# A change to a kernel

A Trainium2 kernel in raw Bass. Each change is traced through the code before it is run; then its result is given, and at the end why.

## The inputs

From the reference program:

~~~python
kernel_name = 'mk_macaron_d1_jaxref_r8_f1ea65'
~~~

The reference program's inputs, by name, type and shape:

~~~text
L0_attn_x: float32 [16, 512, 128]
L0_attn_w_q: float32 [128, 1024]
L0_attn_w_k: float32 [128, 1024]
L0_attn_w_v: float32 [128, 1024]
L0_attn_w_proj: float32 [1024, 128]
L0_attn_b_proj: float32 [128]
L0_attn_ln_gamma: float32 [128]
L0_attn_ln_beta: float32 [128]
L0_ffn_w_gate: float32 [352, 128]
L0_ffn_w_up: float32 [352, 128]
L0_ffn_w_down: float32 [128, 352]
~~~

## The kernel

This version passes the check below. Parts that the changes do not touch are left out, as marked.

~~~python
from contextlib import ExitStack
import concourse.bass as bass
from concourse import mybir
F32 = mybir.dt.float32
F32R = mybir.dt.float32r
ALU = mybir.AluOpType
ACT = mybir.ActivationFunctionType
AX = mybir.AxisListType
B, S, D = 16, 512, 128
NH, HD = 16, 64
PAIRS = NH // 2
NP = B * PAIRS
FF = 352
T = S // 128
# ... lines 15 to 26 left out
    def sb(self, name, shape, dt=F32):
        return self.ctx.enter_context(self.nc.sbuf_tensor(name, shape, dt))
    def ps(self, name, shape):
        return self.ctx.enter_context(self.nc.psum_tensor(name, shape, F32))
    def sem(self, name):
        return self.ctx.enter_context(self.nc.semaphore(name))
# ... lines 33 to 36 left out
def there(n, count):
    return not isinstance(n, int) or 0 <= n < count
def wait(eng, sem, count):
    if not isinstance(count, int) or count > 0:
        eng.wait_ge(sem, count)
class FirstLayer:
# ... lines 43 to 47 left out
    turn_h, down, add = (10, 12, 14, 15), 16, 17
    mom, scale, apply, turn_xm, xf, y0, beta = 18, 19, 20, 21, 22, 22, 32
class LastLayer:
    lead = -1
    mom, scale, apply, gamma = 14, 16, 17, 18
# ... lines 53 to 56 left out
    turn_h, down, add = (49, 50, 51, 52), 54, 55
def batch_at(layer, slot, b, t):
    c = b + layer.lead - slot // 32
    return [c] if slot % 32 == t and 0 <= c < B else []
# ... lines 61 to 64 left out
def half(n):
    return slice(64 * n, 64 * n + 64)
def tiles(ap):
    return ap.rearrange("p (t d) -> p t d", t=T)
def each_tile(ap):
    return ap[:, :].rearrange("p (o d) -> p o d", o=1).broadcast_to([128, T, D])
class Norm:
# ... lines 72 to 85 left out
    def moments(self, nc, dve, c, src):
        v = nc.vector
        for t in range(T):
            ins = v.bn_stats(self.stats[:, t, :], src[:, t * D:(t + 1) * D])
        ins.then_inc(self.s_stats, 1)
        dve.wait_ge(self.s_stats, c + 1)
        v.scalar_tensor_tensor(self.mean[:, :], self.stats[:, :, 1], -1.0, self.stats[:, :, 4], ALU.mult, ALU.subtract)
        for t in range(T):
            ins = v.bn_aggr(self.mv[:, t, :], self.stats[:, t, :])
        ins.then_inc(self.s_mom, 1)
        dve.wait_ge(self.s_mom, c + 1)
        v.tensor_scalar(self.mean[:, :], self.mean[:, :], 0.5, None, ALU.mult)
        v.tensor_scalar(self.var[:, :], self.mv[:, :, 1], self.eps, None, ALU.add).then_inc(self.s_var, 1)
    def scales(self, nc, pool, neg_half, c):
        g = nc.gpsimd
        pool.wait_ge(self.s_var, c + 1)
        g.tensor_tensor(self.rstd[:, :], self.var[:, :], neg_half[:, 0:T], ALU.pow).then_inc(self.s_rstd, 1)
        pool.wait_ge(self.s_rstd, c + 1)
        g.tensor_tensor(self.off[:, :], self.mean[:, :], self.rstd[:, :], ALU.mult).then_inc(self.s_off, 1)
    def apply(self, nc, act, c, dst, src):
        act.wait_ge(self.s_off, c + 1)
        for t in range(T):
            ins = nc.scalar.activation(dst[:, t * D:(t + 1) * D], src[:, t * D:(t + 1) * D], ACT.Identity,
                                       scale=self.rstd[:, t:t + 1], bias=self.off[:, t:t + 1])
        ins.then_inc(self.s_out, 1)
class Quant:
    def __init__(self, mem, name, n):
        self.amax, self.scale, self.tie, self.inv = (
            mem.sb(f"{name}_{k}", [128, n]) for k in ("amax", "scale", "tie", "inv"))
# ... lines 115 to 122 left out
    def maxima(self, nc, dve, c, val, b):
# ... lines 124 to 127 left out
        v.tensor_scalar(self.scale[:, b], self.amax[:, b], -SIXTH, -1e-12, ALU.mult, ALU.min).then_inc(self.s_scales, 1)
        dve.wait_ge(self.s_scales, c + 1)
        v.reciprocal(self.inv[:, b], self.tie[:, b]).then_inc(self.s_inv, 1)
    def divide(self, nc, pool, c, val, b):
        pool.wait_ge(self.s_inv, c + 1)
        nc.gpsimd.tensor_tensor(blocks(val), blocks(val), per_block(self.inv[:, b], b.stop - b.start),
                                ALU.mult).then_inc(self.s_scaled, 1)
    def magics(self, nc, act, c, magic, val):
        act.wait_ge(self.s_scaled, c + 1)
        nc.scalar.activation(magic, val, ACT.Abs, scale=STEPS).then_inc(self.s_magic, 1)
    def round(self, nc, dve, c, magic, val):
        dve.wait_ge(self.s_magic, c + 1)
        nc.vector.scalar_tensor_tensor(val, magic, LEAST, val, ALU.max, ALU.add).then_inc(self.s_added, 1)
        dve.wait_ge(self.s_added, c + 1)
        nc.vector.scalar_tensor_tensor(val, magic, LEAST, val, ALU.max, ALU.subtract).then_inc(self.s_grid, 1)
    def rescale(self, nc, pool, c, val, b):
        pool.wait_ge(self.s_grid, c + 1)
        nc.gpsimd.tensor_tensor(blocks(val), blocks(val), per_block(self.scale[:, b], b.stop - b.start),
                                ALU.mult).then_inc(self.s_quant, 1)
class Ffn:
# ... lines 148 to 154 stand in the diff
        self.hqT = mem.sb(f"{name}hqT", [128, FT, S])
        self.pF = mem.ps(f"{name}pF", [128, S])
        self.qx = Quant(mem, f"{name}qx", T * XB)
        self.qh = Quant(mem, f"{name}qh", T * HB)
        self.s_xqT_ps = mem.sem(f"{name}s_xqT_ps")
        self.s_xqT = mem.sem(f"{name}s_xqT")
# ... lines 161 to 178 left out
    def pe_turn(self, dst, src):
        return self.nc.tensor.transpose(dst, src, self.ident[:, :])
    def pe_x(self, pe, c):
        pe.wait_ge(self.qx.s_quant, c + 1)
        for t in range(T):
            ins = self.pe_turn(self.pF[:, t * D:(t + 1) * D], self.xn[:, t * D:(t + 1) * D])
        ins.then_inc(self.s_xqT_ps, 1)
    def pe_gate(self, pe, c, k):
# ... lines 187 to 190 left out
        for n in range(2):
            ins = self.nc.tensor.matmul(self.bank(c, k)[half(n), 0:FF], self.xqT[:, k * 128 + 64 * n:k * 128 + 64 * n + 64],
                                        self.wguT[:, 0, 0:FF], start=True, stop=True)
        ins.then_inc(self.s_gate, 1)
    def pe_up(self, pe, c, k):
# ... lines 196 to 201 left out
        for n in range(2):
            ins = self.nc.tensor.matmul(self.bank(c, k)[half(n), 0:FF], self.xqT[:, k * 128 + 64 * n:k * 128 + 64 * n + 64],
                                        self.wguT[:, 1, 0:FF], start=True, stop=True)
        ins.then_inc(self.s_up, 1)
    def pe_h(self, pe, c, k):
# ... lines 207 to 212 left out
        row = self.row(k)
        for ch in range(FT):
            f0 = min(ch * 128, FF - 128)
            ins = self.nc.tensor.transpose(self.pF[:, ch * 128:(ch + 1) * 128], row[:, f0:f0 + 128], self.ident[:, :])
        ins.then_inc(self.s_hT_ps, 1)
    def pe_down(self, pe, c):
        pe.wait_ge(self.s_hT, 4 * c + 4)
        for t in range(T):
            for ch in range(FT):
                for n in range(2):
                    ins = self.nc.tensor.matmul(self.pF[half(n), t * D:(t + 1) * D],
                                                self.hqT[:, ch, t * 128 + 64 * n:t * 128 + 64 * n + 64],
                                                self.wdT[:, ch, :], start=ch == 0, stop=ch == FT - 1)
        ins.then_inc(self.s_down, 1)
    def act_x(self, act, c):
        act.wait_ge(self.s_xqT_ps, c + 1)
        self.nc.scalar.activation(self.xqT[:, :], self.pF[:, :], ACT.Copy).then_inc(self.s_xqT, 1)
    def act_tanh(self, act, c, k):
        act.wait_ge(self.s_gate, 4 * c + k + 1)
        self.nc.scalar.activation(self.row(k), self.bank(c, k)[:, 0:FF], ACT.Tanh, scale=0.5).then_inc(self.s_tanh, 1)
    def act_h(self, act, c, k):
        act.wait_ge(self.s_hT_ps, 4 * c + k + 1)
        self.nc.scalar.activation(self.hqT[:, :, k * 128:(k + 1) * 128],
                                  self.pF[:, 0:FP].rearrange("p (c k) -> p c k", c=FT), ACT.Copy).then_inc(self.s_hT, 1)
# ... lines 237 to 240 left out
    def dve_silu(self, dve, c, k):
        dve.wait_ge(self.s_tanh, 4 * c + k + 1)
        self.nc.vector.scalar_tensor_tensor(self.row(k), self.row(k), 1.0, self.bank(c, k)[:, 0:FF],
                                            ALU.add, ALU.mult).then_inc(self.s_silu, 1)
    def dve_h(self, dve, c, k):
        dve.wait_ge(self.s_up, 4 * c + k + 1)
        self.nc.vector.scalar_tensor_tensor(self.row(k), self.row(k), 0.5, self.bank(c, k)[:, 0:FF],
                                            ALU.mult, ALU.mult).then_inc(self.s_h, 1)
# ... lines 249 to 265 left out
def make_program(nc, x_in, w_q, w_k, w_v, w_proj, b_proj, gamma_in, beta_in, w_gate, w_up, w_down, out):
    v, a, g, pe_ = nc.vector, nc.scalar, nc.gpsimd, nc.tensor
    x_g = x_in.rearrange("b (t p) d -> b p t d", p=128)
    out_g = out.rearrange("b (t p) d -> b p t d", p=128)
    KT = S // 128
    GP = 4
    ROUNDS = KT * (NP // GP)
    SCALE = float(HD) ** -0.5
    NW = FT * FP
    def steps(eng, body):
# ... lines 276 to 290 stand in the diff
        neg_half = m.sb("neg_half", [128, T])
        gamma = m.sb("gamma", [128, D])
        beta = m.sb("beta", [128, D])
# ... lines 294 to 300 stand in the diff
        sel = m.sb("sel", [128, 2, 128], F32R)
        xin = m.sb("xin", [128, T * D])
# ... lines 303 to 318 stand in the diff
        REC = m.sb("REC", [128, 4, 4])
        RC = m.sb("RC", [128, 2, 4, 4], F32R)
        RROW = m.sb("RROW", [128, S], F32R)
        nmax = [m.sb(f"nmax{i}", [128, 2, KT], F32R) for i in range(2)]
        pS = m.ps("pS", [128, 2, S])
        pX = m.ps("pX", [128, 2, S])
        pO = m.ps("pO", [128, S])
        pM = m.ps("pM", [128, S])
        F = Ffn(nc, m, "F", ident, wguT, wdT, 0)
        L = Ffn(nc, m, "L", ident, wguT, wdT, 1)
        F.spare, F.alone = (F.pF, pO, pM, pS[:, 0, :]), 0
        L.spare, L.alone = (L.pF, pO, pM, pS[:, 0, :]), B - 1
        norm_x = Norm(m, "nx", 1e-5)
        norm_x1 = Norm(m, "nx1", 1e-5)
        norm_y = Norm(m, "ny", 1e-6)
        norm_x2 = Norm(m, "nx2", 1e-5)
        s_ident = m.sem("s_ident")
        s_const = m.sem("s_const")
# ... lines 337 to 342 stand in the diff
        s_one = m.sem("s_one")
        s_zero = m.sem("s_zero")
        s_ones = m.sem("s_ones")
        s_x = m.sem("s_x")
        s_x1 = m.sem("s_x1")
# ... lines 348 to 360 stand in the diff
        s_va = m.sem("s_va")
        s_qlo = m.sem("s_qlo")
        s_klo = m.sem("s_klo")
        s_xs = m.sem("s_xs")
        s_max = m.sem("s_max")
        s_sh = m.sem("s_sh")
# ... lines 367 to 370 left out
        s_ot = m.sem("s_ot")
        s_l = m.sem("s_l")
        s_lrow = m.sem("s_lrow")
        s_lc = m.sem("s_lc")
        s_rec = m.sem("s_rec")
        s_rhi = m.sem("s_rhi")
        s_rlo = m.sem("s_rlo")
        s_rrow = m.sem("s_rrow")
        s_rb = m.sem("s_rb")
# ... lines 380 to 385 stand in the diff
                wraw = L.h[:, 0:NW].rearrange("p (k f) -> p k f", k=3)
                sp.dma_start(tiles(xin[:, :]), x_g[0]).then_inc(s_x, 16)
                sp.wait_ge(s_pad, 1)
                for k, w in enumerate((w_gate, w_up)):
                    sp.dma_start(wraw[:, k, 0:256].rearrange("p (t d) -> p t d", t=2),
                                 w[0:256, :].rearrange("(t p) d -> p t d", p=128)).then_inc(s_wraw, 16)
# ... lines 392 to 399 stand in the diff
                sp.wait_ge(s_ones, 5)
                def body(b, p, bpar):
                    i = PAIRS * b + p
                    new = 1 - p % 2
                    if p % 2 == 1 and there(i - 2, NP):
                        sp.wait_ge(s_rlo, i // 2)
                        for j in range(4):
                            for hl in range(2):
                                r = 4 * hl + j
                                sp.dma_start(RROW[r:r + 1, :].bitcast(F32), RC[:, hl, j, :].bitcast(F32)).then_inc(s_rrow, 16)
                    if there(i + 1, NP):
                        sp.wait_ge(s_max, 4 * (i + 2))
                        for hd in range(2):
                            sp.dma_start(SH[new][64 * hd:64 * hd + 1, :].bitcast(F32),
                                         nmax[new][:, hd, :].bitcast(F32)).then_inc(s_sh, 16)
                    if p == 4 and there(b + 2, B) and there(b + 1, B):
                        sp.wait_ge(s_x1, b + 2)
                        sp.dma_start(tiles(xin[:, :]), x_g[b + 2]).then_inc(s_x, 16)
                    if p == 6 and there(b - 2, B):
                        sp.wait_ge(s_res, b - 1)
                        sp.dma_start(out_g[b - 2], tiles(X2[b % 2][:, :])).then_inc(s_out, 16)
                    if p % 2 == 0 and there(i - 1, NP):
                        sp.wait_ge(s_lrow, i // 2)
                        for j in range(4):
                            sp.dma_start(LC[:, j, :], LROW[32 * j:32 * j + 1, :]).then_inc(s_lc, 16)
                steps(sp, body)
                sp.wait_ge(s_out, 16 * B)
            @block.gpsimd
            def _(pool):
                g.memset(L.h[:, 0:NW], 0.0).then_inc(s_pad, 1)
# ... lines 430 to 434 left out
                g.memset(ones[:, :], 1.0).then_inc(s_one, 1)
                pool.wait_ge(s_one, 1)
# ... lines 437 to 442 left out
                def first_ffn(b, t):
                    for c, k in parts_at(FirstLayer, FirstLayer.divide_h, b, t):
                        F.pool_divide_h(pool, c, k)
                    for c, k in parts_at(FirstLayer, FirstLayer.rescale_h, b, t):
                        F.pool_rescale_h(pool, c, k)
                    for c in batch_at(FirstLayer, FirstLayer.scale, b, t):
                        norm_x1.scales(nc, pool, neg_half, c)
# ... lines 450 to 456 stand in the diff
                                        ALU.add).then_inc(s_x1b, 1)
                    for c in batch_at(FirstLayer, FirstLayer.scale_x, b, t):
                        if c > 0:
                            norm_x.scales(nc, pool, neg_half, c)
                    for c in batch_at(FirstLayer, FirstLayer.divide_x, b, t):
                        if c > 0:
                            F.pool_divide_x(pool, c)
                    for c in batch_at(FirstLayer, FirstLayer.rescale_x, b, t):
                        if c > 0:
                            F.pool_rescale_x(pool, c)
                def last_ffn(b, t):
                    for c, k in parts_at(LastLayer, LastLayer.divide_h, b, t):
                        L.pool_divide_h(pool, c, k)
                    for c, k in parts_at(LastLayer, LastLayer.rescale_h, b, t):
                        L.pool_rescale_h(pool, c, k)
                    for c in batch_at(LastLayer, LastLayer.scale, b, t):
                        norm_y.scales(nc, pool, neg_half, c)
# ... lines 474 to 483 stand in the diff
                        L.pool_divide_x(pool, c)
                    for c in batch_at(LastLayer, LastLayer.rescale_x, b, t):
                        L.pool_rescale_x(pool, c)
                def body(b, p, bpar):
                    i = PAIRS * b + p
                    par = p % 2
                    for s in range(KT):
                        if s == 0 and p % 2 == 1 and there(i - 2, NP):
                            pool.wait_ge(s_rec, i // 2)
                            wait(pool, s_rrow, 128 * (i // 2 - 1))
                            g.tensor_tensor(RC[:, 0, :, :], REC[:, :, :],
                                            ones[:, 0:16].rearrange("p (h t) -> p h t", h=4), ALU.mult).then_inc(s_rhi, 1)
                            pool.wait_ge(s_rhi, i // 2)
                            g.tensor_tensor(RC[:, 1, :, :], REC[:, :, :], RC[:, 0, :, :].bitcast(F32),
                                            ALU.subtract).then_inc(s_rlo, 1)
                        first_ffn(b, 4 * p + s)
                        last_ffn(b, 4 * p + s)
                        if s == 1 and there(i, NP):
                            pool.wait_ge(s_exp, 4 * i + 2)
                            wait(pool, s_l, (i - 3) // 2 + 1)
                            for hd in range(2):
                                ins = g.tensor_tensor(ES[i % 3][:, hd, :], E[0][:, hd, :], E[1][:, hd, :], ALU.add)
                            ins.then_inc(s_add, 1)
                        if s > 1 and there(i, NP):
                            pool.wait_ge(s_exp, 4 * i + s + 1)
                            pool.wait_ge(s_add, 3 * i + s - 1)
                            for hd in range(2):
                                ins = g.tensor_tensor(ES[i % 3][:, hd, :], ES[i % 3][:, hd, :], E[s][:, hd, :], ALU.add)
                            ins.then_inc(s_add, 1)
                steps(pool, body)
            @block.scalar
            def _(act):
# ... lines 516 to 518 left out
                for k in range(3):
                    act.wait_ge(s_wT_ps, k + 1)
                    src = (pO, pM, pX[:, 0, :])[k]
                    dst = wguT[:, k, :] if k < 2 else wdT[:, :, :].rearrange("p t d -> p (t d)")
                    a.activation(dst, src[:, 0:FP], ACT.Copy, scale=1.0 if k < 2 else 0.5).then_inc(s_wT, 1)
                def first_ffn_psum(b, t):
                    for c in batch_at(FirstLayer, FirstLayer.turn_x + 1, b, t):
                        F.act_x(act, c)
                    for c, k in parts_behind(FirstLayer, FirstLayer.gate, b, t):
                        F.act_tanh(act, c, k)
                    for c, k in parts_behind(FirstLayer, FirstLayer.turn_h, b, t):
# ... lines 530 to 536 stand in the diff
                    for c, k in parts_behind(LastLayer, LastLayer.gate, b, t):
                        L.act_tanh(act, c, k)
                    for c, k in parts_behind(LastLayer, LastLayer.turn_h, b, t):
                        L.act_h(act, c, k)
# ... lines 541 to 549 stand in the diff
                    for c in batch_at(FirstLayer, FirstLayer.magic_x, b, t):
                        if c > 0:
                            F.act_magic_x(act, c)
                def last_ffn(b, t):
# ... lines 554 to 560 stand in the diff
                        L.act_magic_x(act, c)
                def body(b, p, bpar):
                    i = PAIRS * b + p
                    for s in range(KT):
                        t = 4 * p + s
                        first_ffn_psum(b, t)
                        last_ffn_psum(b, t)
                        if there(i, NP):
                            act.wait_ge(s_scores, 4 * i + s + 1)
                            wait(act, s_pv, 4 * i - 3 + s)
                            wait(act, s_add, 3 * i - 2 + max(s - 1, 0))
# ... lines 572 to 591 stand in the diff
                        last_ffn(b, t)
                steps(act, body)
            @block.vector
            def _(dve):
                for i in range(2):
                    v.memset(SH[i][:, :].bitcast(F32), 0.0)
                v.memset(RROW[:, :].bitcast(F32), 0.0)
                v.memset(onesr[:, :].bitcast(F32), 1.0).then_inc(s_ones, 1)
# ... lines 600 to 602 left out
                for j in range(2):
                    for hd in range(2):
                        r = 2 * j + hd
                        v.tensor_tensor(sel[0:8, j, half(hd)], ident[0:8, r:r + 1].broadcast_to([8, 64]),
                                        ident[0:8, 4 + r:5 + r].broadcast_to([8, 64]), ALU.add).then_inc(s_ones, 1)
# ... lines 608 to 615 left out
                def maxima(x, px, t):
                    if there(x, NP):
                        dve.wait_ge(s_xs, 4 * x + t + 1)
                        if t == 0:
                            wait(dve, s_sh, 32 * (x - 1))
                        v.tensor_reduce(nmax[px % 2][:, :, t:t + 1], pX[:, :, :], AX.X, ALU.max,
                                        negate=True).then_inc(s_max, 1)
                def first_ffn_psum(b, t):
# ... lines 624 to 627 left out
                    for c in batch_at(FirstLayer, FirstLayer.add, b, t):
                        dve.wait_ge(F.s_down, c + 1)
                        v.tensor_tensor(X1[c % 3][:, :], F.pF[:, :], xin[:, :], ALU.add).then_inc(s_x1, 1)
                def last_ffn_psum(b, t):
                    for c, k in parts_behind(LastLayer, LastLayer.gate, b, t):
                        L.dve_silu(dve, c, k)
                    for c, k in parts_behind(LastLayer, LastLayer.up, b, t):
                        L.dve_h(dve, c, k)
                    for c in batch_at(LastLayer, LastLayer.add, b, t):
# ... lines 637 to 642 stand in the diff
                        F.dve_round_h(dve, c, k)
                    for c in batch_at(FirstLayer, FirstLayer.mom, b, t):
                        dve.wait_ge(s_x1, c + 1)
                        norm_x1.moments(nc, dve, c, X1[c % 3])
                    for c in batch_at(FirstLayer, FirstLayer.mom_x, b, t):
                        if c > 0:
# ... lines 649 to 657 left out
                def last_ffn(b, t):
                    for c, k in parts_at(LastLayer, LastLayer.max_h, b, t):
                        L.dve_max_h(dve, c, k)
                    for c, k in parts_at(LastLayer, LastLayer.round_h, b, t):
                        L.dve_round_h(dve, c, k)
                    for c in batch_at(LastLayer, LastLayer.mom, b, t):
                        dve.wait_ge(s_yacc, PAIRS // 2 * (c + 1))
                        norm_y.moments(nc, dve, c, Yacc[c % 2])
# ... lines 666 to 676 stand in the diff
                    for c in batch_at(LastLayer, LastLayer.max_x, b, t):
                        dve.wait_ge(norm_x2.s_out, c + 1)
                        L.dve_max_x(dve, c)
                    for c in batch_at(LastLayer, LastLayer.round_x, b, t):
                        L.dve_round_x(dve, c)
                def body(b, p, bpar):
                    i = PAIRS * b + p
                    par = p % 2
                    for s in range(KT):
                        t = 4 * p + s
                        if s == 0 and p % 2 == 1 and there(i - 2, NP):
                            dve.wait_ge(s_lc, 64 * (i // 2))
                            v.reciprocal(REC[:, :, :], LC[:, :, :]).then_inc(s_rec, 1)
# ... lines 690 to 709 stand in the diff
                            dve.wait_ge(s_proj, (i - 3) // 2)
                            dve.wait_ge(s_y0, bo + 1)
                            wait(dve, s_yacc, (i - 5) // 2)
                            v.tensor_tensor(Yacc[yp][:, :], pX[:, 0, :], Yacc[yp][:, :], ALU.add).then_inc(s_yacc, 1)
                        first_ffn(b, t)
# ... lines 715 to 717 left out
            def _(pe):
                pe.wait_ge(s_ident, 3)
                pe.wait_ge(L.qh.s_quant, 1)
                for k in range(3):
                    dst = (pO, pM, pX[:, 0, :])[k]
# ... lines 723 to 732 stand in the diff
                    if kt == 0:
                        pe.wait_ge(s_qlo, i + 1)
# ... lines 735 to 741 stand in the diff
                            ins = pe_.matmul(pS[:, hd, :], lhs, qq[half(hd), :], start=n == 0, stop=n == 3)
                    ins.then_inc(s_scores, 1)
                def for_maxima(x, px, t):
                    if there(x, NP):
                        if t == 0:
# ... lines 747 to 753 stand in the diff
                        ins.then_inc(s_xs, 1)
                def times_v(i, p, kt):
                    if there(i, NP):
                        of, j = (p // GP) % 2, p % GP
                        if j == 0:
# ... lines 759 to 764 stand in the diff
                            ins = pe_.matmul(pO[half(hd), :], VA[of][:, kt, j * 128 + 64 * hd:j * 128 + 64 * hd + 64],
                                             E[kt][:, hd, :], start=kt == 0, stop=kt == KT - 1)
                        ins.then_inc(s_pv, 1)
# ... lines 768 to 774 stand in the diff
                            ins = pe_.matmul(pM[r:r + 32, :], ones[:, 0:32], ES[(i - 2 + j) % 3][:, hd, :], start=True, stop=True)
                    ins.then_inc(s_l, 1)
                def project(i, p):
                    po = (p - 5) % PAIRS
                    pe.wait_ge(s_norm, i - 3)
                    pe.wait_ge(s_max, 4 * min(i + 2, NP))
                    wait(pe, s_yacc, (i - 5) // 2)
                    for t in range(T):
                        for j in range(2):
                            for n in range(2):
                                ins = pe_.matmul(pX[half(n), 0, t * 128:(t + 1) * 128],
                                                 ON[j][:, t * 128 + 64 * n:t * 128 + 64 * n + 64], wp[:, po + j, :],
                                                 start=j == 0, stop=j == 1)
# ... lines 788 to 794 stand in the diff
                            pe.wait_ge(s_wT, 3)
                        F.pe_gate(pe, c, k)
                    for c, k in parts_at(FirstLayer, FirstLayer.up, b, t):
                        F.pe_up(pe, c, k)
                    for c, k in parts_at(FirstLayer, FirstLayer.turn_h, b, t):
                        F.pe_h(pe, c, k)
                    for c in batch_at(FirstLayer, FirstLayer.down, b, t):
                        F.pe_down(pe, c)
                    for c in batch_at(FirstLayer, FirstLayer.turn_xm, b, t):
# ... lines 804 to 810 stand in the diff
                        wait(pe, s_res, c)
                        L.pe_x(pe, c)
                    for c, k in parts_at(LastLayer, LastLayer.gate, b, t):
                        L.pe_gate(pe, c, k)
                    for c, k in parts_at(LastLayer, LastLayer.up, b, t):
                        L.pe_up(pe, c, k)
                    for c, k in parts_at(LastLayer, LastLayer.turn_h, b, t):
                        L.pe_h(pe, c, k)
                    for c in batch_at(LastLayer, LastLayer.down, b, t):
# ... lines 820 to 857 stand in the diff
                            project(i, p)
# ... lines 859 to 876 stand in the diff
        "L0_attn_ln_gamma", "L0_attn_ln_beta", "L0_ffn_w_gate", "L0_ffn_w_up", "L0_ffn_w_down"]
def kernel(**inputs):
    import numpy as _np
    import concourse.bacc as _bacc
    from concourse import mybir as _mybir
# ... lines 882 to 892 left out
~~~

## The check

Each version is built for the chip and then run in the instruction-level simulator with its race detector on. The run must end, and the outputs must be finite and agree with the reference within bounds. A version can fail by a data race, a semaphore race, a deadlock, NaN or inf, wrong values, a read of memory that it has not written, or a refusal by the build. The simulator fills memory that was never written with NaN and refuses most reads of bytes that still belong to an earlier tile.

## Change 1, to the kernel above

~~~diff
--- before.py
+++ after.py
@@ -148,7 +148,6 @@
     def __init__(self, nc, mem, name, ident, wguT, wdT, w0):
         self.nc, self.ident, self.wguT, self.wdT, self.w0 = nc, ident, wguT, wdT, w0
         self.xn = mem.sb(f"{name}xn", [128, T * D])
-        self.xm = mem.sb(f"{name}xm", [128, T * D])
         self.xqT = mem.sb(f"{name}xqT", [128, S])
         self.h = mem.sb(f"{name}h", [128, T * FF])
         self.mag = mem.sb(f"{name}mag", [128, T * FF])
@@ -276,15 +275,14 @@
         for b in range(-2, B + 2):
             for p in range(PAIRS):
                 body(b, p, b % 2)
+    def v_place(r):
+        c, k = r // 8, r % 8
+        p, s = ((-2, 0), (-1, 0), (0, 0), (0, 3), (1, 0), (2, 0), (3, 0), (4, 0))[k]
+        return PAIRS * c + p, 3 if c == 0 and k < 2 else s
     def rounds_at(i, s):
-        if s == 2:
-            return {-1: (0,), 0: (2,)}.get(i, ())
-        if s == 3:
-            return (1,) if i == -1 else (i + 3,) if 0 <= i < ROUNDS - 3 else ()
-        return ()
-    def round_place(i, p, bpar, r):
-        k = r if r < 4 else p + 3
-        return k % 4, (k // 4) % 2, (bpar if k < 8 else 1 - bpar) if k >= 3 else 0
+        return [r for r in range(max(i - 8, 0), min(i + 9, ROUNDS)) if v_place(r) == (i, s)]
+    def rounds_until(i, s):
+        return sum(v_place(r) <= (i, s) for r in range(ROUNDS))
     with ExitStack() as scope:
         m = Mem(nc, scope)
         ident = m.sb("ident", [128, 128])
@@ -294,7 +292,8 @@
         bproj = m.sb("bproj", [128, D])
         wguT = m.sb("wguT", [128, 2, FP])
         wdT = m.sb("wdT", [128, FT, D])
-        w_raw = m.sb("w_raw", [128, 3, NH * HD])
+        wv = m.sb("wv", [128, NH * HD])
+        W = [m.sb(f"W{k}", [128, 2, NH * HD], F32R) for k in ("hi", "lo")]
         wp = m.sb("wp", [128, PAIRS, D])
         ones = m.sb("ones", [128, 128])
         onesr = m.sb("onesr", [128, 128], F32R)
@@ -303,16 +302,17 @@
         X1 = [m.sb(f"X1{i}", [128, T * D]) for i in range(3)]
         Yacc = [m.sb(f"Yacc{i}", [128, T * D]) for i in range(2)]
         X2 = [m.sb(f"X2{i}", [128, T * D]) for i in range(2)]
-        xf = [m.sb(f"xf{i}", [128, S]) for i in range(2)]
-        QH = [m.sb(f"QH{i}", [128, S], F32R) for i in range(4)]
-        QL = [m.sb(f"QL{i}", [128, S], F32R) for i in range(4)]
-        KH = [m.sb(f"KH{i}", [128, S], F32R) for i in range(4)]
-        KL = [m.sb(f"KL{i}", [128, S], F32R) for i in range(4)]
+        xf = m.sb("xf", [128, S])
+        xs = [m.sb(f"xs{k}", [128, S], F32R) for k in ("hi", "lo")]
+        QH = [m.sb(f"QH{i}", [128, S], F32R) for i in range(3)]
+        QL = [m.sb(f"QL{i}", [128, S], F32R) for i in range(3)]
+        KH = [m.sb(f"KH{i}", [128, S], F32R) for i in range(3)]
+        KL = [m.sb(f"KL{i}", [128, S], F32R) for i in range(3)]
         SH = [m.sb(f"SH{i}", [128, S], F32R) for i in range(2)]
         VA = [m.sb(f"VA{i}", [128, KT, S]) for i in range(2)]
         E = [m.sb(f"E{kt}", [128, 2, S]) for kt in range(KT)]
         ES = [m.sb(f"ES{i}", [128, 2, S]) for i in range(3)]
-        OT = [m.sb(f"OT{i}", [128, S]) for i in range(4)]
+        OT = [m.sb(f"OT{i}", [128, S]) for i in range(3)]
         ON = [m.sb(f"ON{i}", [128, S]) for i in range(2)]
         LROW = m.sb("LROW", [128, S])
         LC = m.sb("LC", [128, 4, 4])
@@ -337,6 +337,8 @@
         s_wraw = m.sem("s_wraw")
         s_raw = m.sem("s_raw")
         s_pad = m.sem("s_pad")
+        s_whi = m.sem("s_whi")
+        s_wlo = m.sem("s_wlo")
         s_wT_ps = m.sem("s_wT_ps")
         s_wT = m.sem("s_wT")
         s_wp = m.sem("s_wp")
@@ -348,13 +350,13 @@
         s_x1b = m.sem("s_x1b")
         s_xmT_ps = m.sem("s_xmT_ps")
         s_xf = m.sem("s_xf")
+        s_xlo = m.sem("s_xlo")
         s_y0 = m.sem("s_y0")
         s_gam = m.sem("s_gam")
         s_x2 = m.sem("s_x2")
         s_res = m.sem("s_res")
         s_out = m.sem("s_out")
-        s_q = m.sem("s_q")
-        s_k = m.sem("s_k")
+        s_qk = m.sem("s_qk")
         s_v = m.sem("s_v")
         s_qhi = m.sem("s_qhi")
         s_khi = m.sem("s_khi")
@@ -380,6 +382,7 @@
         s_norm = m.sem("s_norm")
         s_proj = m.sem("s_proj")
         s_yacc = m.sem("s_yacc")
+        raw = [E[k][:, :, :].rearrange("p h n -> p (h n)") for k in range(2)]
         with nc.Block() as block:
             @block.sync
             def _(sp):
@@ -392,8 +395,8 @@
                     sp.dma_start(wraw[0:FF - 256, k, 256:384], w[256:FF, :]).then_inc(s_wraw, 16)
                 sp.dma_start(wraw[:, 2, 0:256], w_down[:, 0:256]).then_inc(s_wraw, 16)
                 sp.dma_start(wraw[:, 2, 256 + FP - FF:FP], w_down[:, 256:FF]).then_inc(s_wraw, 16)
-                for k, w in enumerate((w_q, w_k, w_v)):
-                    sp.dma_start(w_raw[:, k, :], w).then_inc(s_raw, 16)
+                for dst, w in ((raw[0], w_q), (raw[1], w_k), (wv[:, :], w_v)):
+                    sp.dma_start(dst, w).then_inc(s_raw, 16)
                 sp.dma_start(wp[:, :, :], w_proj.rearrange("(j p) d -> p j d", p=128)).then_inc(s_wp, 16)
                 for dst, src in ((gamma, gamma_in), (beta, beta_in), (bproj, b_proj)):
                     sp.dma_start(dst[:, :], src.rearrange("(a d) -> a d", a=1).broadcast_to([128, D])).then_inc(s_const, 16)
@@ -450,7 +453,7 @@
                     for c in batch_at(FirstLayer, FirstLayer.y0, b, t):
                         pool.wait_ge(norm_x1.s_out, c + 1)
                         wait(pool, norm_y.s_out, c - 1)
-                        g.tensor_tensor(tiles(Yacc[c % 2][:, :]), tiles(F.xm[:, :]), each_tile(bproj),
+                        g.tensor_tensor(tiles(Yacc[c % 2][:, :]), tiles(F.xn[:, :]), each_tile(bproj),
                                         ALU.add).then_inc(s_y0, 1)
                     for c in batch_at(FirstLayer, FirstLayer.beta, b, t):
                         g.tensor_tensor(tiles(X1[c % 3][:, :]), tiles(X1[c % 3][:, :]), each_tile(beta),
@@ -474,10 +477,10 @@
                     for c in batch_at(LastLayer, LastLayer.gamma, b, t):
                         if c < B - 1:
                             pool.wait_ge(norm_y.s_out, c + 1)
-                            g.tensor_tensor(tiles(L.xm[:, :]), tiles(L.xm[:, :]), each_tile(gamma), ALU.mult).then_inc(s_gam, 1)
+                            g.tensor_tensor(tiles(L.xn[:, :]), tiles(L.xn[:, :]), each_tile(gamma), ALU.mult).then_inc(s_gam, 1)
                             pool.wait_ge(s_gam, c + 1)
                             wait(pool, s_out, 16 * (c - 1))
-                            g.tensor_tensor(X2[c % 2][:, :], L.xm[:, :], X1[c % 3][:, :], ALU.add).then_inc(s_x2, 1)
+                            g.tensor_tensor(X2[c % 2][:, :], L.xn[:, :], X1[c % 3][:, :], ALU.add).then_inc(s_x2, 1)
                     for c in batch_at(LastLayer, LastLayer.scale_x, b, t):
                         norm_x2.scales(nc, pool, neg_half, c)
                     for c in batch_at(LastLayer, LastLayer.divide_x, b, t):
@@ -530,7 +533,8 @@
                         F.act_h(act, c, k)
                     for c in batch_at(FirstLayer, FirstLayer.xf, b, t):
                         act.wait_ge(s_xmT_ps, c + 1)
-                        a.activation(xf[c % 2][:, :], F.pF[:, :], ACT.Copy).then_inc(s_xf, 1)
+                        a.activation(xs[0][:, :], F.pF[:, :], ACT.Copy)
+                        a.activation(xf[:, :], F.pF[:, :], ACT.Copy).then_inc(s_xf, 1)
                 def last_ffn_psum(b, t):
                     for c in batch_at(LastLayer, LastLayer.turn_x + 1, b, t):
                         L.act_x(act, c)
@@ -541,9 +545,14 @@
                 def first_ffn(b, t):
                     for c, k in parts_at(FirstLayer, FirstLayer.magic_h, b, t):
                         F.act_magic_h(act, c, k)
+                    for c in batch_at(FirstLayer, FirstLayer.down, b, t):
+                        if c == 0:
+                            act.wait_ge(s_raw, 48)
+                            for k in range(2):
+                                a.activation(W[0][:, k, :], raw[k], ACT.Copy).then_inc(s_whi, 1)
                     for c in batch_at(FirstLayer, FirstLayer.apply, b, t):
                         wait(act, s_y0, c)
-                        norm_x1.apply(nc, act, c, F.xm, X1[c % 3])
+                        norm_x1.apply(nc, act, c, F.xn, X1[c % 3])
                     for c in batch_at(FirstLayer, FirstLayer.apply_x, b, t):
                         if c > 0:
                             norm_x.apply(nc, act, c, F.xn, xin)
@@ -554,7 +563,7 @@
                     for c, k in parts_at(LastLayer, LastLayer.magic_h, b, t):
                         L.act_magic_h(act, c, k)
                     for c in batch_at(LastLayer, LastLayer.apply, b, t):
-                        norm_y.apply(nc, act, c, L.xm, Yacc[c % 2])
+                        norm_y.apply(nc, act, c, L.xn, Yacc[c % 2])
                     for c in batch_at(LastLayer, LastLayer.apply_x, b, t):
                         norm_x2.apply(nc, act, c, L.xn, X2[c % 2])
                     for c in batch_at(LastLayer, LastLayer.magic_x, b, t):
@@ -572,20 +581,18 @@
                             a.activation(E[s][:, :, :], pS[:, :, :], ACT.Exp).then_inc(s_exp, 1)
                         if s == 0 and there(i - 1, NP):
                             act.wait_ge(s_pv, 4 * i)
-                            wait(act, s_norm, i - 4)
-                            a.activation(OT[(p - 1) % 4][:, :], pO[:, :], ACT.Copy).then_inc(s_ot, 1)
-                        if s == 0 and there(i + 2, NP):
-                            act.wait_ge(s_q, i + 3)
-                            a.activation(QH[(p + 2) % 4][:, :], pM[:, :], ACT.Copy, scale=SCALE).then_inc(s_qhi, 1)
+                            wait(act, s_norm, i - 3)
+                            a.activation(OT[(i - 1) % 3][:, :], pO[:, :], ACT.Copy).then_inc(s_ot, 1)
                         if s == 1 and there(i + 2, NP):
-                            act.wait_ge(s_k, i + 3)
-                            a.activation(KH[(p + 2) % 4][:, :], pM[:, :], ACT.Copy).then_inc(s_khi, 1)
+                            act.wait_ge(s_qk, i + 3)
+                            a.activation(QH[(i + 2) % 3][:, :], pM[:, :], ACT.Copy, scale=SCALE).then_inc(s_qhi, 1)
+                            a.activation(KH[(i + 2) % 3][:, :], pO[:, :], ACT.Copy).then_inc(s_khi, 1)
                         if s == 2 and p % 2 == 0 and there(i - 1, NP):
                             act.wait_ge(s_l, i // 2)
                             wait(act, s_lc, 64 * (i // 2 - 1))
                             a.activation(LROW[:, :], pM[:, :], ACT.Copy).then_inc(s_lrow, 1)
                         for r in rounds_at(i, s):
-                            kt, of, _ = round_place(i, p, bpar, r)
+                            kt, of = r % 4, (r // 4) % 2
                             act.wait_ge(s_v, r + 1)
                             a.activation(VA[of][:, kt, :], pM[:, :], ACT.Copy).then_inc(s_va, 1)
                         first_ffn(b, t)
@@ -637,6 +644,14 @@
                         dve.wait_ge(L.s_down, c + 1)
                         v.tensor_tensor(X2[c % 2][:, :], L.pF[:, :], X2[c % 2][:, :], ALU.add).then_inc(s_res, 1)
                 def first_ffn(b, t):
+                    for c in batch_at(FirstLayer, FirstLayer.xf, b, t):
+                        dve.wait_ge(s_xf, c + 1)
+                        v.tensor_tensor(xs[1][:, :], F.pF[:, :], xs[0][:, :].bitcast(F32), ALU.subtract).then_inc(s_xlo, 1)
+                    for c in batch_at(FirstLayer, FirstLayer.down, b, t):
+                        if c == 0:
+                            for k in range(2):
+                                dve.wait_ge(s_whi, k + 1)
+                                v.tensor_tensor(W[1][:, k, :], raw[k], W[0][:, k, :].bitcast(F32), ALU.subtract).then_inc(s_wlo, 1)
                     for c, k in parts_at(FirstLayer, FirstLayer.max_h, b, t):
                         F.dve_max_h(dve, c, k)
                     for c, k in parts_at(FirstLayer, FirstLayer.round_h, b, t):
@@ -666,11 +681,11 @@
                     for c in batch_at(LastLayer, LastLayer.gamma, b, t):
                         if c == B - 1:
                             dve.wait_ge(norm_y.s_out, c + 1)
-                            v.tensor_tensor(tiles(L.xm[:, :]), tiles(L.xm[:, :]), each_tile(gamma), ALU.mult).then_inc(s_gam, 1)
+                            v.tensor_tensor(tiles(L.xn[:, :]), tiles(L.xn[:, :]), each_tile(gamma), ALU.mult).then_inc(s_gam, 1)
                             dve.wait_ge(s_gam, c + 1)
                             dve.wait_ge(s_x1b, c + 1)
                             wait(dve, s_out, 16 * (c - 1))
-                            v.tensor_tensor(X2[c % 2][:, :], L.xm[:, :], X1[c % 3][:, :], ALU.add).then_inc(s_x2, 1)
+                            v.tensor_tensor(X2[c % 2][:, :], L.xn[:, :], X1[c % 3][:, :], ALU.add).then_inc(s_x2, 1)
                     for c in batch_at(LastLayer, LastLayer.mom_x, b, t):
                         dve.wait_ge(s_x2, c + 1)
                         norm_x2.moments(nc, dve, c, X2[c % 2])
@@ -690,20 +705,19 @@
                         if s == 3 and there(i - 3, NP):
                             dve.wait_ge(s_rb, i - 2)
                             wait(dve, s_proj, (i - 3) // 2)
-                            v.tensor_tensor(ON[(p - 3) % 2][:, :], OT[(p - 3) % 4][:, :], pM[:, :], ALU.mult).then_inc(s_norm, 1)
+                            v.tensor_tensor(ON[(p - 3) % 2][:, :], OT[(i - 3) % 3][:, :], pM[:, :], ALU.mult).then_inc(s_norm, 1)
                         first_ffn_psum(b, t)
                         last_ffn_psum(b, t)
                         if s < 2:
                             maxima(i + 1, p + 1, s + 2)
                         else:
                             maxima(i + 2, p, s - 2)
-                        if s == 0 and there(i + 2, NP):
+                        if s == 1 and there(i + 2, NP):
                             dve.wait_ge(s_qhi, i + 3)
-                            v.scalar_tensor_tensor(QL[(p + 2) % 4][:, :], pM[:, :], SCALE, QH[(p + 2) % 4][:, :].bitcast(F32),
+                            v.scalar_tensor_tensor(QL[(i + 2) % 3][:, :], pM[:, :], SCALE, QH[(i + 2) % 3][:, :].bitcast(F32),
                                                    ALU.mult, ALU.subtract).then_inc(s_qlo, 1)
-                        if s == 1 and there(i + 2, NP):
                             dve.wait_ge(s_khi, i + 3)
-                            v.scalar_tensor_tensor(KL[(p + 2) % 4][:, :], pM[:, :], 1.0, KH[(p + 2) % 4][:, :].bitcast(F32),
+                            v.scalar_tensor_tensor(KL[(i + 2) % 3][:, :], pO[:, :], 1.0, KH[(i + 2) % 3][:, :].bitcast(F32),
                                                    ALU.mult, ALU.subtract).then_inc(s_klo, 1)
                         if s == 1 and p % 2 == 1 and there(i - 4, NP):
                             bo, yp = (b, bpar) if p >= 4 else (b - 1, 1 - bpar)
@@ -723,10 +737,14 @@
                     for ch in range(FT):
                         ins = F.pe_turn(dst[:, ch * 128:(ch + 1) * 128], L.h[:, k * FP + ch * 128:k * FP + (ch + 1) * 128])
                     ins.then_inc(s_wT_ps, 1)
-                def per_head(k, p, x):
-                    for hd in range(2):
-                        ins = pe_.matmul(pM[half(hd), :], w_raw[:, k, p * 128 + 64 * hd:p * 128 + 64 * hd + 64], x,
-                                         start=True, stop=True)
+                def query_key(p):
+                    cols = slice(p * 128, p * 128 + 128)
+                    for turn in range(2):
+                        for n, (w, x) in enumerate(((0, 0), (0, 1), (1, 0))):
+                            for side in range(2):
+                                k = (side + turn) % 2
+                                ins = pe_.matmul((pM, pO)[k][:, :], W[w][half(side), k, cols], xs[x][half(side), :],
+                                                 start=turn == 0 and n == 0, stop=turn == 1 and n == 2)
                     return ins
                 def scores(i, p, kt):
                     cols = slice(kt * 128, kt * 128 + 128)
@@ -735,7 +753,7 @@
                         pe.wait_ge(s_klo, i + 1)
                         pe.wait_ge(s_sh, 32 * (i + 1))
                     wait(pe, s_exp, 4 * i + kt)
-                    f = p % 4
+                    f = i % 3
                     for n, (kk, qq) in enumerate(((KH[f], QH[f]), (KH[f], QL[f]), (KL[f], QH[f]), (onesr, SH[p % 2]))):
                         for hd in range(2):
                             lhs = kk[half(hd), :] if n == 3 else kk[half(hd), cols]
@@ -747,7 +765,7 @@
                             pe.wait_ge(s_khi, x + 1)
                             wait(pe, s_yacc, (x - 5) // 2)
                         wait(pe, s_max, 4 * x + t)
-                        f = px % 4
+                        f = x % 3
                         for hd in range(2):
                             ins = pe_.matmul(pX[:, hd, :], QH[f][half(hd), :].rearrange("p (q t) -> p t q", t=KT)[:, t, :], KH[f][half(hd), :],
                                              start=True, stop=True)
@@ -759,6 +777,7 @@
                             pe.wait_ge(s_va, i + kt + 1)
                         if kt == 0:
                             wait(pe, s_ot, i)
+                            pe.wait_ge(s_klo, min(i + 3, NP))
                         if not there(i + 1, NP):
                             pe.wait_ge(s_exp, 4 * i + kt + 1)
                         for hd in range(2):
@@ -768,7 +787,7 @@
                 def row_sums(i):
                     pe.wait_ge(s_add, 3 * i)
                     wait(pe, s_norm, min(i - 3, NP))
-                    pe.wait_ge(s_klo, min(i + 3, NP))
+                    pe.wait_ge(s_qlo, min(i + 3, NP))
                     for j in range(2):
                         for hd in range(2):
                             r = 32 * (2 * j + hd)
@@ -788,7 +807,7 @@
                     ins.then_inc(s_proj, 1)
                 def first_ffn(b, t):
                     for c in batch_at(FirstLayer, FirstLayer.turn_x, b, t):
-                        wait(pe, s_xf, c)
+                        wait(pe, s_xlo, c)
                         F.pe_x(pe, c)
                     for c, k in parts_at(FirstLayer, FirstLayer.gate, b, t):
                         if c == 0 and k == 0:
@@ -804,7 +823,7 @@
                         pe.wait_ge(norm_x1.s_out, c + 1)
                         pe.wait_ge(s_x1, c + 1)
                         for n in range(T):
-                            ins = F.pe_turn(F.pF[:, n * D:(n + 1) * D], F.xm[:, n * D:(n + 1) * D])
+                            ins = F.pe_turn(F.pF[:, n * D:(n + 1) * D], F.xn[:, n * D:(n + 1) * D])
                         ins.then_inc(s_xmT_ps, 1)
                 def last_ffn(b, t):
                     for c in batch_at(LastLayer, LastLayer.turn_x, b, t):
@@ -820,38 +839,37 @@
                         L.pe_down(pe, c)
                 def body(b, p, bpar):
                     i = PAIRS * b + p
-                    x = xf[bpar if p + 2 < PAIRS else 1 - bpar][:, :]
-                    p2 = (p + 2) % PAIRS
                     for s in range(KT):
                         if there(i, NP):
                             scores(i, p, s)
                         if s == 3 and there(i - 3, NP):
                             pe.wait_ge(s_rrow, 128 * ((i - 1) // 2))
                             pe.wait_ge(s_lrow, min(i, NP) // 2)
-                            pe.wait_ge(s_klo, min(i + 3, NP))
+                            pe.wait_ge(s_qlo, min(i + 3, NP))
                             wait(pe, s_norm, i - 3)
                             pe_.matmul(pM[:, :], sel[0:64, (i - 3) % 2, :], RROW[0:64, :], start=True, stop=True).then_inc(s_rb, 1)
                         if s < 2:
                             for_maxima(i + 1, p + 1, s + 2)
                         else:
                             for_maxima(i + 2, p + 2, s - 2)
-                        if s == 0:
-                            times_v(i - 1, (p - 1) % PAIRS, KT - 1)
-                        else:
-                            times_v(i, p, s - 1)
-                        if s == 0 and there(i + 2, NP):
+                        if s == 1 and there(i + 2, NP):
                             if p == 6:
-                                pe.wait_ge(s_xf, b + 2)
+                                pe.wait_ge(s_xlo, b + 2)
                             if i == -2:
-                                pe.wait_ge(s_raw, 48)
+                                pe.wait_ge(s_wlo, 2)
                                 pe.wait_ge(s_wp, 16)
                                 pe.wait_ge(s_ones, 5)
                                 pe.wait_ge(s_one, 1)
-                            wait(pe, s_va, min(i + 3, ROUNDS) if i > 0 else 2 if i == 0 else 0)
-                            per_head(0, p2, x).then_inc(s_q, 1)
-                        if s == 1 and there(i + 2, NP):
-                            pe.wait_ge(s_qlo, i + 3)
-                            per_head(1, p2, x).then_inc(s_k, 1)
+                            wait(pe, s_va, rounds_until(i, 0))
+                            wait(pe, s_ot, i)
+                            query_key((p + 2) % PAIRS).then_inc(s_qk, 1)
+                        if s == 0:
+                            times_v(i - 1, (p - 1) % PAIRS, KT - 1)
+                        if s == 2:
+                            times_v(i, p, 0)
+                            times_v(i, p, 1)
+                        if s == 3:
+                            times_v(i, p, 2)
                         first_ffn(b, 4 * p + s)
                         last_ffn(b, 4 * p + s)
                         if s == 1 and p % 2 == 1 and there(i - 4, NP):
@@ -859,18 +877,17 @@
                         if s == 2 and p % 2 == 0 and there(i - 1, NP):
                             row_sums(i)
                         for r in rounds_at(i, s):
-                            kt, of, xb = round_place(i, p, bpar, r)
-                            pe.wait_ge(s_klo, min(i + 3, NP))
+                            kt, of = r % 4, (r // 4) % 2
                             wait(pe, s_va, r)
-                            if there(i - 3, NP):
-                                pe.wait_ge(s_norm, i - 2)
-                            elif i == 2:
+                            pe.wait_ge(s_qlo, i + 3 if s == 3 else i + 2)
+                            wait(pe, s_norm, i - 2 if s == 3 else i - 3)
+                            if i == 3:
                                 pe.wait_ge(s_lrow, 1)
-                            if p == 5:
+                            if p == 6:
                                 pe.wait_ge(s_xf, b + 2)
                             for n in range(2):
-                                ins = pe_.matmul(pM[half(n), :], xf[xb][:, kt * 128 + 64 * n:kt * 128 + 64 * n + 64],
-                                                 w_raw[:, 2, of * S:of * S + S], start=True, stop=True)
+                                ins = pe_.matmul(pM[half(n), :], xf[:, kt * 128 + 64 * n:kt * 128 + 64 * n + 64],
+                                                 wv[:, of * S:of * S + S], start=True, stop=True)
                             ins.then_inc(s_v, 1)
                 steps(pe, body)
 _INS = ["L0_attn_x", "L0_attn_w_q", "L0_attn_w_k", "L0_attn_w_v", "L0_attn_w_proj", "L0_attn_b_proj",
~~~

### Trace

**1. Hunks in order.**
- `Ffn` loses `xm`.
- `v_place`, `rounds_at` and `rounds_until` replace the V schedule.
- `w_raw` becomes `wv` plus `W` hi/lo. `xf` becomes single and `xs` hi/lo is new. QH/QL/KH/KL and OT go from 4 to 3.
- Semaphores: `s_whi`, `s_wlo`, `s_xlo`, `s_qk` are added; `s_q`, `s_k` removed.
- `raw` views `E[0]`, `E[1]`; SP loads w_q and w_k there, w_v into `wv`.
- Pool: y0 reads `F.xn`; gamma and the X2 add use `L.xn`.
- ACT: `xs[0]` and `xf` copies from pF, W hi copies, OT/QH/KH index `% 3`, KH from pO.
- DVE: xs lo, W lo, last gamma on `L.xn`, QL from pM and KL from pO at s=1.
- PE: `query_key` into pM and pO, `f = i % 3`, `times_v` moved, waits changed, V rounds re-placed.

**2. Space and operands.** Bytes per partition removed: xm 4096, w_raw 12288, xf 2048, Q/K 8192, OT 2048, total 28672. Added: wv 4096, W 16384, xs 4096, total 24576. Usage falls by 4096. A `raw[k]` view has 2*512 = 1024 columns, equal to NH*HD. Both `query_key` operands are F32R, and each subtract takes at most one PSUM input.

**3. V placement.** Rounds 0..7 land at (-2,3), (-1,3), (0,0), (0,3), (1,0), (2,0), (3,0), (4,0); round 8 at (6,0), 11 at (8,3), 127 at (124,0). The order is monotone. The `rounds_at` window from i-8 to i+8 holds every r, since r lies between i and i+3. Readers: `times_v(0,0)` at (0,2) needs s_va 1, kt=2 at (0,3) needs 3, kt=3 at (1,0) needs 4. For i=8, kt=3 runs at (9,0), after round 11. VA[0] is rewritten from (6,0), and its last reader `times_v(3,3)` was at (4,0). Round 12 at (9,0) overwrites VA[1] after `times_v(7,3)` at (8,0). No slot clashes.

**4. Is `xf` or `xs` overwritten early?** `p == 6` waiting for `s_xlo >= b+2` fits batch b+1 being turned at slot 21 and copied at slot 22, at (5,1) and (5,2). The last V round of batch b is at p=4. The last `query_key` of batch b is at (5,1), before `first_ffn` issues `turn_xm` in the same PE step. ACT waits `s_xmT_ps`, and TensorE matmuls complete in order. DVE reads `xs[0]` after `s_xf`, carried by the later of two ACT instructions on a strict FIFO. `wait(pe, s_xlo, c)` in turn_x protects pF from both readers. These lifetimes hold.

**5. W and E.** At batch 0's down slot ACT waits `s_raw` 48 and increments s_whi to 1, then 2; DVE waits k+1, then raises s_wlo. The first exp into E[0] follows `s_scores`, behind the `query_key` that waited `s_wlo` 2. So E is not overwritten under DVE. Batch 0's `turn_h` slots end at 15, so its quantisation does not need DVE work queued behind this wait.

**6. Pool and ACT sharing of `xn`.** `norm_x1.apply(c)` follows the down product and thus `pe_x(c)`. The next `norm_x.apply` has no direct s_y0 wait. It waits `s_off`, produced by Pool after y0 if `scale_x` comes later; each core takes its share in order, so completion of s_off covers y0. PE's read of xn is covered on ACT by the `s_xmT_ps` wait at slot 22, given a later `apply_x`. The slot constants are left out. The printed xin load, after `s_x1` of slot 17 and issued at p=4, fits a late slot but does not prove it. For L, gamma, add, `s_x2` and moments form a chain before `norm_x2.apply`; the earlier `pe_x` is followed by `act_x`.

**7. pO sharing.** At (i,0) `times_v(i-1,3)` ends pair i-1 and ACT copies OT, giving s_ot = i. `query_key` waits `s_ot` i. KL's read raises s_klo to i+3, and `times_v(i,0)` at s=2 waits `min(i+3, NP)`. For i=0 this is 3; for i=127 it is 128. Closed by those two waits.

**8. pM sharing.** Prior users at (i,1): a V round at (i,0), closed by `rounds_until(i, 0)`; the broadcast at (i-1,3), whose norm must reach i-3. `query_key` does not name s_norm, but ACT does `wait(act, s_norm, i - 3)` before s_ot = i, so it is implied. `row_sums` waits `s_qlo` i+3. The V round at (3,0) waits `s_lrow` 1, because no broadcast at i=2 did so; later odd steps inherit the broadcast's wait. A round at (8,3) waits s_norm 6, covering that step's broadcast.

**9. Rings of three.** At (i,1) slot (i+2)%3 replaces pair i-1, whose scores ended at (i-1,3), before `query_key` on PE. OT[(i-1)%3] replaces pair i-4, protected by s_norm i-3. `for_maxima(i+2)` at s=2 waits s_khi i+3.

**10. Moved `times_v` and cycles.** kt=0 and 1 at s=2 follow `scores(i,2)`, which waits s_exp 4i+2; kt=2 follows 4i+3; kt=3 follows 4i+4. The tail has its explicit wait. PE at (i,1) needs ACT's OT of (i,0), which needs DVE's norm of (i-1,3), which needs PE's broadcast there. All point backwards. s_qk then releases ACT and DVE. No cycle found.

**11. `query_key` arithmetic.** Turn 0 sends rows 0:64 to pM and rows 64:128 to pO; turn 1 swaps. Each bank gets 3 terms × 2 halves, one start and one stop, covering hi·hi, hi·lo, lo·hi. Dropping lo·lo is a small error.

**12. Do two row tiles meet in one bank?** The end of turn 0 is pO from rows 64:128, and the next instruction is pO from rows 0:64, with no wait. The Trainium skill (PSUM) says different row tiles may not write one bank at once and that software must order them; on silicon this is a real hazard. It also says matmuls start and complete in program order. The printed check is a simulator with a race detector, and whether it models overlap between row tiles of one queue cannot be read from the code. Treated as one in-order queue, the accumulation is ordered.

**13. Weighing.** Step 12 is the riskiest new access: possible as a bank conflict, ordered if TensorE counts as in order. Step 6 is the other residue, resting on unseen slots. The riskiest cross-engine access is pO between KL and `times_v`, closed by `pe.wait_ge(s_klo, min(i + 3, NP))`. No deadlock, stale read or value error emerges, so a pass is the forecast, with a data race as the main alternative.

Verdict before the run: it passes the check (chance of passing: 62 in 100).

### Result

The version failed with a data race.

~~~text
PsumBankConflict: PSUM bank conflict (core 0): PE WRITE(pO) and the earlier PE WRITE(pO) both use PSUM bank 4, partitions 0-31, and nothing orders them: the earlier instruction is PE instruction #75 and engine PE is only synchronized with PE instructions through #69. PSUM collision: two Tensor Engine matmuls from different row tiles (stationary operands at SBUF partitions 64 and 0, tiling mode 64x128) write the same PSUM bank quadrant (partitions 0-127 and 0-127) without ordering. The PE array runs different row tiles of one tiling mode concurrently; on trn2 this is NRT error 1004 (PSUM_COLLISION) at 4 or more fp32 columns per matmul and silently wrong sums at 1-2 columns.
Prior Instruction I-13590 :  PE Matmult out=[dt.float32@pO_set:[[512, 128], [1, 512]]] in=[dt.float32r@xshi_set+32768:[[512, 64], [1, 512]], dt.float32r@Wlo_set+132096:[[2048, 64], [1, 128]]] start_tensor_calc=False stop_tensor_calc=False tile_size=(64, 128) tile_position=(64, 0) 
Current Instruction I-13591 :  PE Matmult out=[dt.float32@pO_set:[[512, 128], [1, 512]]] in=[dt.float32r@xshi_set:[[512, 64], [1, 512]], dt.float32r@Whi_set+1024:[[2048, 64], [1, 128]]] start_tensor_calc=False stop_tensor_calc=False tile_size=(64, 128) tile_position=(0, 0) 
~~~

## Trying a fix

Step 12 found this fault. At the turn boundary of `query_key`, the prior instruction I-13590 writes `pO` from partition 64 (`W[1]`, `xs[0]`), and I-13591 writes `pO` from partition 0 (`W[0]`, `xs[0]`). PE's self-sync reaches only #69, short of #75. One 128-row contraction per term removes the second row tile, for `pM` too.

~~~diff
--- before.py
+++ after.py
@@ -740,10 +740,8 @@
                 def query_key(p):
                     cols = slice(p * 128, p * 128 + 128)
-                    for turn in range(2):
-                        for n, (w, x) in enumerate(((0, 0), (0, 1), (1, 0))):
-                            for side in range(2):
-                                k = (side + turn) % 2
-                                ins = pe_.matmul((pM, pO)[k][:, :], W[w][half(side), k, cols], xs[x][half(side), :],
-                                                 start=turn == 0 and n == 0, stop=turn == 1 and n == 2)
+                    for n, (w, x) in enumerate(((0, 0), (0, 1), (1, 0))):
+                        for k in range(2):
+                            ins = pe_.matmul((pM, pO)[k][:, :], W[w][:, k, cols], xs[x][:, :],
+                                             start=n == 0, stop=n == 2)
                     return ins
                 def scores(i, p, kt):
~~~

Each bank now receives three full-row products with one start and one stop, so no two row tiles meet in it, and the last of the six matmuls still raises `s_qk` after both banks. The sum over 128 rows is the same up to rounding; space and semaphore counts stay. `scores` and `for_maxima` keep one row half per bank. The remaining risk is a fault hidden behind this early one, chiefly the sharing of `xn`, which rests on left-out slots. Chance of passing: 80 in 100.

The patched version passed the check.

The run confirms that full-row products in `query_key` pass the check, and that the feared `xn` fault did not show; the patched version was not run on a chip. The patch cures the fault: in `query_key`, `pM` and `pO` are each written from one full row tile. It gives up the `half(side)` split, in which the two row halves took turns on the two banks.

## Why change 1 failed

The rule comes from the PSUM page of the Trainium skill: different row tiles may not write one bank at the same time, and software has to order them. Completion in program order does not supply this, since it does not keep two matmuls from running together.

Before the change `per_head` contracted over all rows of `w_raw` and split only the output partitions with `half(hd)`, so no bank saw two row tiles from it. A chip would be harmed: both matmuls write 512 columns, far above the 4 at which the error is raised.

The trace in hindsight. Step 12 reached the exact pair, the "end of turn 0" into pO from rows 64:128 and then pO from rows 0:64 "with no wait". It then set this aside with "Treated as one in-order queue, the accumulation is ordered". It had cited the page's demand that software order such writes, and let the order of completion outweigh it.

Whether the detector models this could not be read from the code, as the step says. Yet the hazard was called real on silicon, and a race detector was part of the check, which called for a forecast of failure. Any call of `query_key` meets the pair, the first one at i = -2. Step 12 also left out pM, which has the same swap.

Step 13 then ranked a certain unordered pair as merely "possible" and forecast a pass. The space sum in step 2, the placements in step 3 and the rings in step 9 recount correctly, and the patched version passed with all of them unchanged.

To carry over. When a matmul group splits its contraction over `half(...)` row tiles, list the row tile, bank and quadrants of each TensorE write, and compare writes that are not neighbours too: the two at the swap on `pM` have both `pO` writes between them. Two different row tiles of one tiling mode that write the same bank and quadrant need a semaphore wait or an explicit drain between them, a bank for each row tile as in `scores`, or one row tile in their place, such as one full-row contraction, since queue order is not enough.
